# A change to a kernel

A Trainium2 kernel in Tile. Each change is traced through the code before it is run; then its result is given, and at the end why.

## The inputs

The reference program's inputs, by name, type and shape:

~~~text
x: float32 [128, 128, 256]
adj: int32 [128, 128, 128]
L0_gnn_W: float32 [256, 256]
L0_gnn_a_src: float32 [4, 64]
L0_gnn_a_dst: float32 [4, 64]
L1_gnn_weight: float32 [3, 256, 256]
L1_gnn_w_ih: float32 [768, 256]
L1_gnn_w_hh: float32 [768, 256]
L1_gnn_b_ih: float32 [768]
L1_gnn_b_hh: float32 [768]
L2_gnn_adj: float32 [1]
L2_gnn_weight: float32 [4, 256, 256]
L2_gnn_bias: float32 [256]
L3_gnn_W: float32 [256, 256]
L3_gnn_a: float32 [1, 512]
~~~

## The kernel

This version passes the check below.

~~~python
from contextlib import ExitStack
import concourse.bass as bass
import concourse.tile as tile
from concourse import mybir
from concourse.bass import ts
from concourse.masks import make_identity
from concourse._compat import with_exitstack
F32 = mybir.dt.float32
BF16 = mybir.dt.bfloat16
I32 = mybir.dt.int32
AF = mybir.ActivationFunctionType
ALU = mybir.AluOpType
AX = mybir.AxisListType
P = 128
N = 128
D = 256
C = D // P
H, F = 4, 64
L = 3
R = 4
Q = 32
G = 4
GATES, OTHERS = 4, 4
EPS = 1e-5
SLOPE = 0.2
NEG = -1e30
SEL = {"r": 0, "z": 1, "nh": 2, "ni": 2}
TERMS = {"r": {"h0", "h1", "a0", "a1"}, "z": {"h0", "h1", "a0", "a1"}, "nh": {"h0", "h1"}, "ni": {"a0", "a1"}}
AHEAD, BEHIND = 1, 1
STEPS = """
tttttttttttttttttttttttttttttttttttttttttttttttttttttttttttttttttttttttttttttttttttttttttttttttttttt
ttttttttttttttttttttlllhhhhhhhhhhhhhhhhhhhhhhhhhhhhhhhhhhhhhhhhhhhhhhhhhhhhhhhhhhhhhhhhhhhhhhhhhhhhh
hhhhhhhhhhhhhhhhhhhhhhhhhhhhhhhhhhhhhhhhhhhbbbbbbbbbbbbbbbbbbbbbbbbbbbbbbbbbbbbbbbbbbbbbbbbbbbbbbbbb
bbbbbbbbbbbbbbbbbbbbbbbbbbbbbbbbbbbbbbbbbbbbbbbbbbbbbbbbbbbbbbbbbbbbbbbbbbbbbbbbbbbbbbbbbbbbbbbbbbbb
bbbbbbbbbbbbbbbbbbbbbbbbbbbbbbbbbbbbbbbbbbbm
"""
LETTERS = {"b": ("b", 0), "h": ("h", 1), "l": ("l", 1), "m": ("l", 0), "t": ("t", -1)}
ORDER = [LETTERS[s] for s in STEPS if s in LETTERS]
@with_exitstack
def kernel_body(ctx: ExitStack, tc: tile.TileContext, a: dict, out: bass.AP):
    nc = tc.nc
    x, adj = a["x"], a["adj"]
    B = x.shape[0]
    NG = B // G
    cp = ctx.enter_context(tc.tile_pool(name="const", bufs=1))
    sp = ctx.enter_context(tc.tile_pool(name="work", bufs=1))
    dp = ctx.enter_context(tc.tile_pool(name="scratch", bufs=2, space=bass.MemoryType.DRAM))
    pp = ctx.enter_context(tc.tile_pool(name="psum", bufs=1, space=bass.MemoryType.PSUM))
    def bank(*shape, tag="ps"):
        t = pp.tile([P, 512], F32, tag=tag, name=tag, bufs=GATES if tag == "gate" else OTHERS)
        n = 1
        for s in shape:
            n *= s
        if len(shape) == 1:
            return t[:, :n]
        names = "abcd"[: len(shape)]
        sizes = {k: s for k, s in zip(names[1:], shape[1:])}
        return t[:, :n].rearrange(f"p ({' '.join(names)}) -> p {' '.join(names)}", **sizes)
    def matmul(ps, lhsT, rhs, start=True, stop=True):
        nc.tensor.matmul(ps, lhsT, rhs, start=start, stop=stop)
    def transpose(ps, src):
        nc.tensor.transpose(ps, src, ident)
    ident = cp.tile([P, P], F32, tag="ident", name="ident")
    make_identity(nc, ident)
    neghalf = cp.tile([P, G], F32, tag="neghalf", name="neghalf")
    nc.gpsimd.memset(neghalf, -0.5)
    negone = cp.tile([P, 1], F32, tag="negone", name="negone")
    nc.gpsimd.memset(negone, -1.0)
    unmet = cp.tile([P, NG], F32, tag="unmet", name="unmet")
    def squares(t, src):
        for b in range(P // Q):
            nc.sync.dma_start(
                t[ts(b, Q)].rearrange("r (i s) -> r i s", s=Q),
                src.rearrange("(i r) m -> r i m", r=Q)[:, :, ts(b, Q)],
            )
    def load_adj(st):
        st["adj"] = sp.tile([P, G, N], I32, tag="adj", name=f"adj_{st['g']}", bufs=5)
        nc.sync.dma_start(st["adj"], adj[st["graphs"]].rearrange("g n m -> n g m"))
    def load_rows(st):
        st["x0"] = sp.tile([P, G, D], F32, tag="x0", name=f"x0_{st['g']}")
        nc.sync.dma_start(st["x0"], x[st["graphs"]].rearrange("g n d -> n g d"))
    def load_x_squares(st):
        st["x0s"] = sp.tile([P, C, G * N], F32, tag="x0s", name=f"x0s_{st['g']}")
        for c in range(C):
            squares(st["x0s"][:, c, :], x[st["graphs"]].rearrange("g n d -> (g n) d")[:, ts(c, P)])
    def load_adj_squares(st):
        st["adj_s"] = sp.tile([P, G * N], I32, tag="adj_s", name=f"adj_s_{st['g']}")
        squares(st["adj_s"], adj[st["graphs"]].rearrange("g n m -> (g n) m"))
    def loads(st):
        for load in (load_x_squares, load_adj, load_rows, load_adj_squares):
            if st["g"] != 0 or load is load_adj_squares:
                load(st)
            yield
    def state(g):
        return {"g": g, "graphs": slice(g * G, (g + 1) * G), "relations": 1, "first": g == 0, "last": g == NG - 1}
    states = {0: state(0)}
    w0 = cp.tile([P, C, D + 2 * H], F32, tag="w0", name="w0")
    nc.sync.dma_start(w0[:, :, :D], a["L0_gnn_W"].rearrange("(c p) o -> p c o", p=P))
    vec = sp.tile([P, 4, D], F32, tag="y", name="vec", bufs=2)
    nc.sync.dma_start(vec[:, 0, :], a["L0_gnn_a_src"].rearrange("h f -> (h f)").partition_broadcast(P))
    nc.sync.dma_start(vec[:, 1, :], a["L0_gnn_a_dst"].rearrange("h f -> (h f)").partition_broadcast(P))
    load_x_squares(states[0])
    load_adj(states[0])
    w1 = []
    for l, tag in enumerate(("hr", "xb", "x3T")):
        w1.append(sp.tile([P, C, D], F32, tag=tag, name=f"w1_{l}"))
        nc.sync.dma_start(w1[l], a["L1_gnn_weight"][l].rearrange("(c p) o -> p c o", p=P))
    wih = []
    for e, tag in enumerate(("wh3", "x2")):
        wih.append(sp.tile([P, 3 * D], F32, tag=tag, name=f"wih_{e}"))
        nc.sync.dma_start(wih[e], a["L1_gnn_w_ih"][e * P : (e + 1) * P, :])
    load_rows(states[0])
    whh = cp.tile([P, C, 3 * D], F32, tag="whh", name="whh")
    nc.sync.dma_start(whh, a["L1_gnn_w_hh"].rearrange("(c p) o -> p c o", p=P))
    bih = cp.tile([P, 3 * C], F32, tag="bih", name="bih")
    nc.sync.dma_start(bih, a["L1_gnn_b_ih"])
    bhh = cp.tile([P, 3 * C], F32, tag="bhh", name="bhh")
    nc.sync.dma_start(bhh, a["L1_gnn_b_hh"])
    w3 = cp.tile([P, C, D + 2], F32, tag="w3", name="w3")
    nc.sync.dma_start(w3[:, :, :D], a["L3_gnn_W"].rearrange("(c p) o -> p c o", p=P))
    nc.sync.dma_start(vec[:, 2, :], a["L3_gnn_a"][0, :D].partition_broadcast(P))
    nc.sync.dma_start(vec[:, 3, :], a["L3_gnn_a"][0, D:].partition_broadcast(P))
    w2 = cp.tile([P, C, D], F32, tag="w2", name="w2")
    def load_w2(t, r):
        nc.sync.dma_start(t, a["L2_gnn_weight"][r].rearrange("(c p) o -> p c o", p=P))
        return t
    load_w2(w2, 0)
    b2 = cp.tile([P, D], F32, tag="b2", name="b2")
    nc.sync.dma_start(b2, a["L2_gnn_bias"].partition_broadcast(P))
    for i in range(4):
        for c in range(C):
            w, nh = (w0, H) if i < 2 else (w3, 1)
            prod = sp.tile([P, D], F32, tag="n", name=f"prod_{c}_{i}", bufs=2)
            nc.vector.tensor_mul(prod, w[:, c, :D], vec[:, i, :])
            lo = D + i % 2 * nh
            nc.vector.tensor_reduce(w[:, c, lo : lo + nh], prod.rearrange("p (h f) -> p h f", h=nh), AX.X, ALU.add)
    identb = cp.tile([P, P], BF16, tag="identb", name="identb")
    nc.vector.tensor_copy(identb, ident)
    picks = {}
    for S in (G * H, G):
        one = sp.tile([3 * S, S], F32, tag="pick", name=f"one_{S}", bufs=2)
        nc.vector.tensor_add(one, ident[: 3 * S, :S], ident[: 3 * S, S : 2 * S])
        nc.vector.tensor_add(one, one, ident[: 3 * S, 2 * S : 3 * S])
        picks[S] = cp.tile([3 * S, S, P], BF16, tag=f"pick{S}", name=f"pick_{S}")
        nc.vector.tensor_copy(picks[S], one.unsqueeze(2).to_broadcast([3 * S, S, P]))
    bhalf = cp.tile([P, 2 * C], F32, tag="bhalf", name="bhalf")
    nc.vector.tensor_add(bhalf, bih[:, : 2 * C], bhh[:, : 2 * C])
    nc.vector.tensor_scalar(bhalf, bhalf, 0.5, None, ALU.mult)
    bhn = cp.tile([P, C], F32, tag="bhn", name="bhn")
    nc.vector.tensor_scalar(bhn, bhh[:, 2 * C :], 0.5, None, ALU.mult)
    wc = cp.tile([P, L, C, 3 * D], F32, tag="wc", name="wc")
    def fold_weights():
        for l in range(L):
            w1T = sp.tile([P, C, D], F32, tag="agT", name=f"w1T_{l}", bufs=4)
            for e in range(C):
                ps = bank(C, P)
                for c in range(C):
                    transpose(ps[:, c, :], w1[l][:, c, ts(e, P)])
                nc.scalar.copy(w1T[:, e, :].rearrange("p (c d) -> p c d", c=C), ps)
            for c in range(C):
                for lo, hi in ((0, 512), (512, 3 * D)):
                    ps = bank(hi - lo)
                    for e in range(C):
                        matmul(ps, w1T[:, e, ts(c, P)], wih[e][:, lo:hi], start=e == 0, stop=e == C - 1)
                    nc.vector.tensor_copy(wc[:, l, c, lo:hi], ps)
    def to_dram(name, *parts):
        d = dp.tile([sum(part.shape[1] for part in parts) * P, P], F32, tag="turn", name=f"d_{name}", bufs=4)
        lo = 0
        for part in parts:
            hi = lo + part.shape[1] * P
            nc.sync.dma_start(d[lo:hi].rearrange("(k p) m -> p k m", p=P), part)
            lo = hi
        return d
    def from_dram(name, d):
        t = sp.tile([P, d.shape[0]], F32, tag="sq", name=f"sq_{name}", bufs=4)
        squares(t, d)
        return t
    def turn_rows(st, x, tag, name, bufs, by_pe):
        if by_pe:
            yield
            yield
            t = sp.tile([P, C, G * N], F32, tag=tag, name=name, bufs=bufs)
            for c in range(C):
                ps = bank(G, N)
                for g in range(G):
                    transpose(ps[:, g, :], x[:, g, ts(c, P)])
                nc.scalar.copy(t[:, c, :].rearrange("p (g n) -> p g n", g=G), ps)
        else:
            d = to_dram(name, *(x[:, :, ts(c, P)] for c in range(C)))
            yield
            s = from_dram(name, d)
            yield
            t = sp.tile([P, C, G * N], F32, tag=tag, name=name, bufs=bufs)
            nc.vector.transpose(t.rearrange("p c m -> p (c m)"), s)
        st[tag] = t
        yield
    def layernorm(y, st, name, bufs=1):
        g0 = st["g"]
        sums = sp.tile([P, G, 6], F32, tag="st", name=f"st_{name}_{g0}", bufs=2)
        mv = sp.tile([P, G, 2], F32, tag="mv", name=f"mv_{name}_{g0}", bufs=2)
        rs = sp.tile([P, G], F32, tag="rs", name=f"rs_{name}_{g0}", bufs=2)
        mr = sp.tile([P, G], F32, tag="mr", name=f"mr_{name}_{g0}", bufs=2)
        def half(k):
            for g in range(k, k + 2):
                nc.vector.bn_stats(sums[:, g, :], y[:, g, :])
        def rest():
            for g in range(G):
                nc.vector.bn_aggr(mv[:, g, :], sums[:, g, :])
            nc.vector.tensor_scalar(rs, mv[:, :, 1], EPS, None, ALU.add)
            nc.gpsimd.tensor_tensor(rs, rs, neghalf[:, :G], ALU.pow)
            yield
            nc.vector.scalar_tensor_tensor(mr, mv[:, :, 0], -1.0, rs, ALU.mult, ALU.mult)
            yield
            o = sp.tile([P, G, D], F32, tag=name, name=f"{name}_{g0}", bufs=bufs)
            for g in range(G):
                nc.scalar.activation(
                    o[:, g, :], y[:, g, :], AF.Identity, bias=mr[:, g : g + 1], scale=rs[:, g : g + 1]
                )
                if g % 2:
                    yield
            st[name] = o
        return half, rest
    def residual_elu_norm(y, xin, st, name, layer, bufs=1):
        g0 = st["g"]
        half, rest = layernorm(y, st, name, bufs)
        halves = [slice(k, k + 2) for k in range(0, G, 2)]
        ts_ = []
        for s in halves:
            t = sp.tile([P, 2, D], F32, tag="elu", name=f"elu_{layer}_{g0}_{s.start}", bufs=2)
            ts_.append(t)
            nc.vector.tensor_scalar(t, y[:, s], 0.0, None, ALU.min)
            yield
            nc.scalar.activation(t, t, AF.Exp)
            yield
        for s, t in zip(halves, ts_):
            nc.vector.scalar_tensor_tensor(t, y[:, s], 0.0, t, ALU.max, ALU.add)
            nc.vector.scalar_tensor_tensor(y[:, s], t, -1.0, xin[:, s], ALU.add, ALU.add)
            yield
            half(s.start)
            yield
        yield from rest()
    def softmax_unscaled(em, nm, den, cols):
        nc.vector.scalar_tensor_tensor(em, em, SLOPE, em, ALU.mult, ALU.max)
        nc.vector.tensor_reduce(nm[:, cols], em, AX.X, ALU.max, negate=True)
        yield
        for r, i in enumerate(range(cols.start, cols.stop)):
            nc.scalar.activation(
                em[:, r, :], em[:, r, :], AF.Exp, bias=nm[:, i : i + 1], accum_out=den[:, i : i + 1]
            )
            if r % 4 == 3:
                yield
    def as_rows(st, cols, name):
        h = cols.shape[2]
        t = sp.tile([P, 3, G, h], BF16, tag="split", name=f"split_{name}", bufs=2)
        r = sp.tile([P, G, h], F32, tag="rest", name=f"rest_{name}", bufs=2)
        nc.vector.tensor_copy(t[:, 0], cols)
        nc.vector.tensor_sub(r, cols, t[:, 0])
        nc.vector.tensor_copy(t[:, 1], r)
        nc.vector.tensor_sub(t[:, 2], r, t[:, 1])
        yield
        k = 3 * G * h
        ps = pp.tile([P, 1024], BF16, tag="ps", name="psb", bufs=OTHERS)[:k, :N]
        nc.tensor.transpose(ps, t.rearrange("p k g h -> p (k g h)"), identb)
        yield
        st["rows"] = sp.tile([k, N], BF16, tag="rows", name=f"rows_{name}", bufs=2)
        nc.scalar.copy(st["rows"], ps)
        yield
    def absent(adj_t, name):
        nbias = sp.tile([P, G, N], F32, tag="nbias", name=f"nbias_{name}", bufs=2)
        nc.vector.tensor_scalar(nbias, adj_t, 0.0, NEG, ALU.is_le, ALU.mult)
        return nbias
    def head(st):
        g0, adj_t = st["g"], st["adj"]
        by_pe = st["first"]
        xT = sp.tile([P, C, G * N], F32, tag="x0T", name=f"x0T_{g0}")
        nc.vector.transpose(xT.rearrange("p c m -> p (c m)"), st["x0s"].rearrange("p c m -> p (c m)"))
        yield
        nbias = absent(adj_t, f"0_{g0}")
        yield
        if st["relations"] < R:
            above = sp.tile([P, G, N], F32, tag="adj_T", name=f"above_{g0}")
            nc.scalar.activation(above, adj_t, AF.Relu, bias=negone, accum_out=unmet[:, g0 : g0 + 1])
        yield
        wh = sp.tile([P, G, D + 2 * H], F32, tag="wh0", name=f"wh0_{g0}")
        for g in range(G):
            ps = bank(D + 2 * H)
            for c in range(C):
                matmul(ps, xT[:, c, ts(g, N)], w0[:, c, :], start=c == 0, stop=c == C - 1)
            yield
            nc.scalar.copy(wh[:, g, :], ps)
            yield
        yield from as_rows(st, wh[:, :, D + H :], f"0_{g0}")
        rows = st["rows"]
        nm = sp.tile([P, G * H], F32, tag="nm", name=f"nm0_{g0}", bufs=2)
        den = sp.tile([P, G * H], F32, tag="den", name=f"den0_{g0}", bufs=2)
        ems = []
        for k in range(0, G, 2):
            em = sp.tile([P, 2, H, N], F32, tag="em", name=f"em0_{g0}_{k}", bufs=2)
            for g in range(k, k + 2):
                ps = bank(H, N)
                for h in range(H):
                    matmul(ps[:, h, :], picks[G * H][:, g * H + h, :], rows)
                yield
                for h in range(H):
                    nc.vector.scalar_tensor_tensor(
                        em[:, g - k, h, :], ps[:, h, :], wh[:, g, D + h : D + h + 1], nbias[:, g, :], ALU.add, ALU.add
                    )
                yield
            blocks = em.rearrange("p g h n -> p (g h) n")
            yield from softmax_unscaled(blocks, nm, den, slice(k * H, (k + 2) * H))
            ems.append(em if by_pe else to_dram(f"em0_{g0}_{k}", blocks))
            yield
        for i, k in enumerate(range(0, G, 2)):
            if not by_pe:
                ems[i] = from_dram(f"em0_{g0}_{k}", ems[i])
            yield
        y = sp.tile([P, G, D], F32, tag="y", name=f"y0_{g0}", bufs=2)
        nc.vector.reciprocal(den, den)
        yield
        for i, k in enumerate(range(0, G, 2)):
            aT = sp.tile([P, 2, H, N], F32, tag="aT", name=f"aT0_{g0}_{k}", bufs=2)
            if by_pe:
                for j in range(2):
                    ps = bank(H, N)
                    for h in range(H):
                        transpose(ps[:, h, :], ems[i][:, j, h, :])
                    nc.vector.tensor_copy(aT[:, j], ps)
            else:
                nc.vector.transpose(aT.rearrange("p g h n -> p (g h n)"), ems[i])
            yield
            cols = slice(k * H, (k + 2) * H)
            ps = bank(2, H, F)
            for j in range(2):
                for h in range(H):
                    matmul(ps[:, j, h, :], aT[:, j, h, :], wh[:, k + j, ts(h, F)])
            yield
            nc.vector.tensor_tensor(
                y[:, k : k + 2, :].rearrange("p g (h f) -> p (g h) f", h=H),
                ps.rearrange("p g h f -> p (g h) f"),
                den[:, cols].unsqueeze(2).to_broadcast([P, 2 * H, F]),
                ALU.mult,
            )
            yield
        yield from residual_elu_norm(y, st["x0"], st, "x1", "0", bufs=2)
        st["edge"] = sp.tile([P, G, N], F32, tag="edge", name=f"edge_{g0}", bufs=2)
        nc.vector.tensor_scalar(st["edge"], adj_t, 0.0, None, ALU.not_equal)
        yield
        yield from turn_rows(st, st["x1"], "hT", f"h0T_{g0}", 3, by_pe)
    def neighbours(src, edge, name, into, c):
        ps = bank(G, N)
        for g in range(G):
            matmul(ps[:, g, :], src[:, g, :], edge[:, g, :])
        yield
        into[c] = sp.tile([P, G * N], F32, tag="agT", name=name, bufs=4)
        nc.vector.tensor_copy(into[c], ps.rearrange("p g n -> p (g n)"))
        yield
    def body(st):
        g0, x1, edge, hT = st["g"], st["x1"], st["edge"], st["hT"]
        agT = {}
        for c in range(C):
            yield from neighbours(x1[:, :, ts(c, P)], edge, f"agT0{c}_{g0}", agT, c)
        turns = None
        for l in range(L):
            hn = sp.tile([P, C, G * N], F32, tag="hT", name=f"h{l + 1}T_{g0}", bufs=3)
            ag_next = {}
            def turn(c, hn=hn, into=ag_next, l=l):
                if l == L - 1:
                    return
                ps = bank(G, N)
                for g in range(G):
                    transpose(ps[:, g, :], hn[:, c, ts(g, N)])
                yield
                hN = sp.tile([P, G, N], F32, tag="hN", name=f"h{l + 1}N{c}_{g0}", bufs=2)
                nc.scalar.copy(hN, ps)
                yield
                yield from neighbours(hN, edge, f"agT{l + 1}{c}_{g0}", into, c)
            late = []
            for c in range(C):
                gate = {}
                n = sp.tile([P, G * N], F32, tag="n", name=f"n{l}{c}_{g0}", bufs=2)
                d = sp.tile([P, G * N], F32, tag="d", name=f"d{l}{c}_{g0}", bufs=2)
                def part(name, *terms, c=c, gate=gate, l=l, hT=hT, agT=agT):
                    fresh = name not in gate
                    if fresh:
                        gate[name] = bank(G * N, tag="gate"), {"h0", "h1", "a0", "a1"} & TERMS[name]
                    ps, left = gate[name]
                    for term in terms:
                        k = int(term[1])
                        w, v = (whh, hT[:, k, :]) if term[0] == "h" else (wc[:, l], agT[k])
                        left.remove(term)
                        matmul(ps, w[:, k, ts(SEL[name] * C + c, P)], v, start=fresh, stop=not left)
                        fresh = False
                def sigmoid(name, col, c=c, gate=gate, l=l):
                    t = sp.tile([P, G * N], F32, tag="rz", name=f"{name}{l}{c}_{g0}", bufs=3)
                    nc.scalar.activation(t, gate[name][0], AF.Tanh, bias=bhalf[:, col : col + 1], scale=0.5)
                    return t
                def new(c=c, gate=gate, n=n, sigmoid=sigmoid):
                    tr = sigmoid("r", c)
                    yield
                    nc.scalar.activation(n, gate["nh"][0], AF.Identity, bias=bhn[:, c : c + 1], scale=0.5)
                    yield
                    nc.vector.scalar_tensor_tensor(n, tr, 1.0, n, ALU.add, ALU.mult)
                    yield
                def new_rest(c=c, gate=gate, n=n, d=d, hT=hT):
                    nc.vector.tensor_add(n, n, gate["ni"][0])
                    yield
                    nc.scalar.activation(n, n, AF.Tanh, bias=bih[:, 2 * C + c : 2 * C + c + 1])
                    yield
                    nc.gpsimd.tensor_sub(d, hT[:, c, :], n)
                    yield
                def update(c=c, d=d, n=n, hn=hn, sigmoid=sigmoid):
                    tz = sigmoid("z", C + c)
                    yield
                    nc.vector.scalar_tensor_tensor(d, tz, 1.0, d, ALU.add, ALU.mult)
                    nc.vector.scalar_tensor_tensor(hn[:, c, :], d, 0.5, n, ALU.mult, ALU.add)
                    yield
                if c == 0 and l > 0:
                    part("r", "h0", "a0")
                    yield
                    part("nh", "h0")
                    part("ni", "a0")
                    yield
                    yield from late_update
                    part("z", "h0", "a0")
                    yield
                    turned = late_turn
                    next(turned)
                    yield
                    part("r", "h1")
                    part("nh", "h1")
                    yield
                    next(turned)
                    yield
                    part("z", "h1")
                    yield
                    next(turned)
                    yield
                    next(turned)
                    yield
                    part("r", "a1")
                    yield
                    yield from new()
                    part("ni", "a1")
                    yield
                    yield from new_rest()
                    part("z", "a1")
                    yield
                else:
                    part("r", "h0", "h1")
                    yield
                    if c > 0:
                        yield from late_update
                    part("r", "a0", "a1")
                    yield
                    turned = late_turn if c > 0 else iter(())
                    for _ in turned:
                        yield
                        break
                    part("nh", "h0", "h1")
                    yield
                    yield from new()
                    for _ in turned:
                        yield
                        break
                    part("ni", "a0", "a1")
                    yield
                    yield from new_rest()
                    yield from turned
                    part("z", "h0", "h1")
                    yield
                    part("z", "a0", "a1")
                    yield
                late_update, late_turn = update(), turn(c)
            hT, agT = hn, ag_next
        yield from late_update
        st["h"] = hT
    def tail(st):
        g0, x1, hT, adj_t, relations = st["g"], st["x1"], st["h"], st["adj"], st["relations"]
        y = sp.tile([P, G, D], F32, tag="y", name=f"y1_{g0}", bufs=2)
        for c in range(C):
            ps = bank(G, N)
            for g in range(G):
                transpose(ps[:, g, :], hT[:, c, ts(g, N)])
            yield
            nc.vector.tensor_add(y[:, :, ts(c, P)], ps, x1[:, :, ts(c, P)])
            yield
        half, rest = layernorm(y, st, "x2")
        for k in range(0, G, 2):
            half(k)
            yield
        yield from rest()
        x2 = st["x2"]
        xb = sp.tile([P, G, D], F32, tag="xb", name=f"xb_{g0}")
        for g in range(G):
            nc.gpsimd.tensor_add(xb[:, g, :], x2[:, g, :], b2)
        yield
        adj_T = sp.tile([P, G, N], I32, tag="adj_T", name=f"adj_T_{g0}")
        nc.vector.transpose(adj_T.rearrange("p g n -> p (g n)"), st["adj_s"])
        y = sp.tile([P, G, D], F32, tag="y", name=f"y2_{g0}", bufs=2)
        half, rest = layernorm(y, st, "x3", bufs=2)
        step = G // relations
        for k in range(0, G, step):
            rel = sp.tile([P, step, relations, N], F32, tag="rel", name=f"rel_{g0}_{k}")
            for r in range(relations):
                nc.vector.tensor_scalar(rel[:, :, r, :], adj_T[:, k : k + step, :], float(r + 1), None, ALU.is_equal)
            yield
            hr = sp.tile([P, C, step, relations, N], F32, tag="hr", name=f"hr_{g0}_{k}")
            for c in range(C):
                ps = bank(step, relations, N)
                for g in range(k, k + step):
                    matmul(ps[:, g - k], x2[:, g, ts(c, P)], rel[:, g - k])
                yield
                nc.scalar.copy(hr[:, c], ps)
                yield
            for pair in range(k, k + step, 2):
                graphs = range(pair, min(pair + 2, k + step))
                ps = bank(len(graphs), D)
                for i in graphs:
                    for r in range(relations):
                        w = w2 if r == 0 else load_w2(sp.tile([P, C, D], F32, tag="w2r", name=f"w2r_{r}_{i}"), r)
                        for c in range(C):
                            matmul(
                                ps[:, i - pair, :],
                                hr[:, c, i - k, r, :],
                                w[:, c, :],
                                start=r == 0 and c == 0,
                                stop=r == relations - 1 and c == C - 1,
                            )
                yield
                s = slice(graphs.start, graphs.stop)
                nc.vector.tensor_add(y[:, s, :], ps, xb[:, s, :])
                yield
        for k in range(0, G, 2):
            half(k)
            yield
        yield from rest()
        x3 = st["x3"]
        nbias = absent(adj_t, f"3_{g0}")
        yield
        yield from turn_rows(st, x3, "x3T", f"x3T_{g0}", 1, st["last"])
        xT = st["x3T"]
        wh = sp.tile([P, G, D + 2], F32, tag="wh3", name=f"wh3_{g0}")
        for g in range(G):
            ps = bank(D + 2)
            for c in range(C):
                matmul(ps, xT[:, c, ts(g, N)], w3[:, c, :], start=c == 0, stop=c == C - 1)
            yield
            nc.scalar.copy(wh[:, g, :], ps)
            yield
        yield from as_rows(st, wh[:, :, D + 1 :], f"3_{g0}")
        em = sp.tile([P, G, N], F32, tag="em3", name=f"em3_{g0}")
        nm = sp.tile([P, G], F32, tag="nm", name=f"nm3_{g0}", bufs=2)
        den = sp.tile([P, G], F32, tag="den", name=f"den3_{g0}", bufs=2)
        ps = bank(G, N)
        for g in range(G):
            matmul(ps[:, g, :], picks[G][:, g, :], st["rows"])
        yield
        for g in range(G):
            nc.vector.scalar_tensor_tensor(
                em[:, g, :], ps[:, g, :], wh[:, g, D : D + 1], nbias[:, g, :], ALU.add, ALU.add
            )
        yield
        yield from softmax_unscaled(em, nm, den, slice(0, G))
        nc.vector.reciprocal(den, den)
        yield
        aT = sp.tile([P, G, N], F32, tag="aT3", name=f"aT3_{g0}")
        ps = bank(G, N)
        for g in range(G):
            transpose(ps[:, g, :], em[:, g, :])
        yield
        nc.scalar.copy(aT, ps)
        yield
        y = sp.tile([P, G, D], F32, tag="y", name=f"y3_{g0}", bufs=2)
        for k in range(0, G, 2):
            ps = bank(2, D)
            for g in range(k, k + 2):
                matmul(ps[:, g - k, :], aT[:, g, :], wh[:, g, :D])
            yield
            nc.vector.tensor_tensor(
                y[:, k : k + 2, :], ps, den[:, k : k + 2].unsqueeze(2).to_broadcast([P, 2, D]), ALU.mult
            )
            yield
        yield from residual_elu_norm(y, x3, st, "o", "3")
        nc.sync.dma_start(out[st["graphs"]].rearrange("g n d -> n g d"), st["o"])
        yield
    running = {}
    def advance(which, g):
        if not 0 <= g < NG:
            return
        st = states.setdefault(g, state(g))
        if (which, g) not in running:
            running[which, g] = {"l": loads, "h": head, "b": body, "t": tail}[which](st)
        next(running[which, g], None)
    for p in range(-AHEAD, NG + BEHIND):
        if p == 0:
            fold_weights()
        for which, ahead in ORDER:
            advance(which, p + ahead)
    last = {}
    for i in nc.cur_bb.bb.instructions:
        if i.engine in last and i.opcode != "TilePoolBoundary":
            tc.add_manual_dep(
                i,
                last[i.engine].name,
                mybir.DependencyInfo(mybir.DependencyClass.NoSync, mybir.DependencyReason.DATA),
                reason="in the order written",
            )
        if i.opcode != "TilePoolBoundary":
            last[i.engine] = i
    total = sp.tile([P, 1], F32, tag="total", name="total")
    nc.vector.tensor_reduce(total, unmet, AX.X, ALU.add)
    ones = sp.tile([P, 1], F32, tag="ones", name="ones")
    nc.vector.memset(ones, 1.0)
    ps = bank(1)
    matmul(ps[:1, :], total, ones)
    again = sp.tile([1, 1], I32, tag="again", name="again")
    nc.vector.tensor_scalar(again, ps[:1, :], 0.0, None, ALU.is_gt)
    redo = nc.values_load(again[:1, :1], min_val=0, max_val=1)
    with tc.If(redo > 0):
        with tc.For_i(0, B, G) as first:
            graphs = bass.ds(first, G)
            st = {"g": "all", "graphs": graphs, "relations": R, "first": False, "last": False}
            for stage in (loads, head, body, tail):
                for _ in stage(st):
                    pass
_INS = [
    "x", "adj", "L0_gnn_W", "L0_gnn_a_src", "L0_gnn_a_dst", "L1_gnn_weight", "L1_gnn_w_ih", "L1_gnn_w_hh",
    "L1_gnn_b_ih", "L1_gnn_b_hh", "L2_gnn_weight", "L2_gnn_bias", "L3_gnn_W", "L3_gnn_a",
]
_OUT = ((128, 128, 256), "float32")
def kernel(**inputs):
    import numpy as _np
    import concourse.bacc as _bacc
    import concourse.tile as _tile
    from concourse import mybir as _mybir
    from concourse.bass_utils import run_bass_kernel_spmd as _run
    laid = {name: _np.asarray(inputs[name]) for name in _INS}
    for name in ("L1_gnn_w_ih", "L1_gnn_w_hh", "L3_gnn_W"):
        laid[name] = laid[name].T
    for name in ("L1_gnn_b_ih", "L1_gnn_b_hh"):
        laid[name] = laid[name].reshape(-1, P).T
    nc = _bacc.Bacc("TRN2", target_bir_lowering=False, num_devices=1)
    arrays, args = {}, {}
    for name in _INS:
        v = _np.ascontiguousarray(laid[name])
        arrays[f"in_{name}_dram"] = v
        args[name] = nc.dram_tensor(
            f"in_{name}_dram", v.shape, _mybir.dt.from_np(v.dtype), kind="ExternalInput"
        ).ap()
    shape, dtype = _OUT
    out = nc.dram_tensor("out_0_dram", shape, _mybir.dt.from_np(_np.dtype(dtype)), kind="ExternalOutput").ap()
    with _tile.TileContext(nc) as tc:
        kernel_body(tc, args, out)
    r = _run(nc, [arrays], core_ids=[0])
    return r.results[0]["out_0_dram"]
~~~

## The check

Each version is built for the chip and then run in the instruction-level simulator with its race detector on. The run must end, and the outputs must be finite and agree with the reference within bounds. A version can fail by a data race, a semaphore race, a deadlock, NaN or inf, wrong values, a read of memory that it has not written, or a refusal by the build. The simulator fills memory that was never written with NaN and refuses most reads of bytes that still belong to an earlier tile. Tile gives a tile its slot at its first write; tiles of one tag take their slots in the order in which the code first writes them, while other ready work may be reordered; a deadlock over slots is found when the kernel is built.

## Change 1, to the kernel above

~~~diff
--- before.py
+++ after.py
@@ -28,11 +28,9 @@
 TERMS = {"r": {"h0", "h1", "a0", "a1"}, "z": {"h0", "h1", "a0", "a1"}, "nh": {"h0", "h1"}, "ni": {"a0", "a1"}}
 AHEAD, BEHIND = 1, 1
 STEPS = """
-tttttttttttttttttttttttttttttttttttttttttttttttttttttttttttttttttttttttttttttttttttttttttttttttttttt
-ttttttttttttttttttttlllhhhhhhhhhhhhhhhhhhhhhhhhhhhhhhhhhhhhhhhhhhhhhhhhhhhhhhhhhhhhhhhhhhhhhhhhhhhhh
-hhhhhhhhhhhhhhhhhhhhhhhhhhhhhhhhhhhhhhhhhhhbbbbbbbbbbbbbbbbbbbbbbbbbbbbbbbbbbbbbbbbbbbbbbbbbbbbbbbbb
-bbbbbbbbbbbbbbbbbbbbbbbbbbbbbbbbbbbbbbbbbbbbbbbbbbbbbbbbbbbbbbbbbbbbbbbbbbbbbbbbbbbbbbbbbbbbbbbbbbbb
-bbbbbbbbbbbbbbbbbbbbbbbbbbbbbbbbbbbbbbbbbbbm
+tttttttttttttttttttttttttttttttttttttttttttttttttttttttttttttttttlllhhhhhhhhhhhhhhhhhhhhhhhhhhhhhhhh
+hhhhhhhhhhhhhhhhhhhhhhbbbbbbbbbbbbbbbbbbbbbbbbbbbbbbbbbbbbbbbbbbbbbbbbbbbbbbbbbbbbbbbbbbbbbbbbbbbbbb
+bbbbbbbbbbbbbbbbbbbbbbbbbbbbbbhm
 """
 LETTERS = {"b": ("b", 0), "h": ("h", 1), "l": ("l", 1), "m": ("l", 0), "t": ("t", -1)}
 ORDER = [LETTERS[s] for s in STEPS if s in LETTERS]
@@ -46,8 +44,12 @@
     sp = ctx.enter_context(tc.tile_pool(name="work", bufs=1))
     dp = ctx.enter_context(tc.tile_pool(name="scratch", bufs=2, space=bass.MemoryType.DRAM))
     pp = ctx.enter_context(tc.tile_pool(name="psum", bufs=1, space=bass.MemoryType.PSUM))
+    taken = {}
+    def ring(pool, shape, dtype, tag, name, bufs):
+        k = taken[tag] = (taken.get(tag, -1) + 1) % bufs
+        return pool.tile(shape, dtype, tag=f"{tag}_{k}", name=name, bufs=1)
     def bank(*shape, tag="ps"):
-        t = pp.tile([P, 512], F32, tag=tag, name=tag, bufs=GATES if tag == "gate" else OTHERS)
+        t = ring(pp, [P, 512], F32, tag, tag, GATES if tag == "gate" else OTHERS)
         n = 1
         for s in shape:
             n *= s
@@ -74,7 +76,7 @@
                 src.rearrange("(i r) m -> r i m", r=Q)[:, :, ts(b, Q)],
             )
     def load_adj(st):
-        st["adj"] = sp.tile([P, G, N], I32, tag="adj", name=f"adj_{st['g']}", bufs=5)
+        st["adj"] = ring(sp, [P, G, N], I32, "adj", f"adj_{st['g']}", 5)
         nc.sync.dma_start(st["adj"], adj[st["graphs"]].rearrange("g n m -> n g m"))
     def load_rows(st):
         st["x0"] = sp.tile([P, G, D], F32, tag="x0", name=f"x0_{st['g']}")
@@ -96,17 +98,17 @@
     states = {0: state(0)}
     w0 = cp.tile([P, C, D + 2 * H], F32, tag="w0", name="w0")
     nc.sync.dma_start(w0[:, :, :D], a["L0_gnn_W"].rearrange("(c p) o -> p c o", p=P))
-    vec = sp.tile([P, 4, D], F32, tag="y", name="vec", bufs=2)
+    vec = ring(sp, [P, 4, D], F32, "y", "vec", 2)
     nc.sync.dma_start(vec[:, 0, :], a["L0_gnn_a_src"].rearrange("h f -> (h f)").partition_broadcast(P))
     nc.sync.dma_start(vec[:, 1, :], a["L0_gnn_a_dst"].rearrange("h f -> (h f)").partition_broadcast(P))
     load_x_squares(states[0])
     load_adj(states[0])
     w1 = []
-    for l, tag in enumerate(("hr", "xb", "x3T")):
+    for l, tag in enumerate(("hr", "xb", "x3T_0")):
         w1.append(sp.tile([P, C, D], F32, tag=tag, name=f"w1_{l}"))
         nc.sync.dma_start(w1[l], a["L1_gnn_weight"][l].rearrange("(c p) o -> p c o", p=P))
     wih = []
-    for e, tag in enumerate(("wh3", "x2")):
+    for e, tag in enumerate(("wh3", "x2_0")):
         wih.append(sp.tile([P, 3 * D], F32, tag=tag, name=f"wih_{e}"))
         nc.sync.dma_start(wih[e], a["L1_gnn_w_ih"][e * P : (e + 1) * P, :])
     load_rows(states[0])
@@ -130,7 +132,7 @@
     for i in range(4):
         for c in range(C):
             w, nh = (w0, H) if i < 2 else (w3, 1)
-            prod = sp.tile([P, D], F32, tag="n", name=f"prod_{c}_{i}", bufs=2)
+            prod = ring(sp, [P, D], F32, "n", f"prod_{c}_{i}", 2)
             nc.vector.tensor_mul(prod, w[:, c, :D], vec[:, i, :])
             lo = D + i % 2 * nh
             nc.vector.tensor_reduce(w[:, c, lo : lo + nh], prod.rearrange("p (h f) -> p h f", h=nh), AX.X, ALU.add)
@@ -138,7 +140,7 @@
     nc.vector.tensor_copy(identb, ident)
     picks = {}
     for S in (G * H, G):
-        one = sp.tile([3 * S, S], F32, tag="pick", name=f"one_{S}", bufs=2)
+        one = ring(sp, [3 * S, S], F32, "pick", f"one_{S}", 2)
         nc.vector.tensor_add(one, ident[: 3 * S, :S], ident[: 3 * S, S : 2 * S])
         nc.vector.tensor_add(one, one, ident[: 3 * S, 2 * S : 3 * S])
         picks[S] = cp.tile([3 * S, S, P], BF16, tag=f"pick{S}", name=f"pick_{S}")
@@ -151,7 +153,7 @@
     wc = cp.tile([P, L, C, 3 * D], F32, tag="wc", name="wc")
     def fold_weights():
         for l in range(L):
-            w1T = sp.tile([P, C, D], F32, tag="agT", name=f"w1T_{l}", bufs=4)
+            w1T = ring(sp, [P, C, D], F32, "agT", f"w1T_{l}", 4)
             for e in range(C):
                 ps = bank(C, P)
                 for c in range(C):
@@ -164,7 +166,7 @@
                         matmul(ps, w1T[:, e, ts(c, P)], wih[e][:, lo:hi], start=e == 0, stop=e == C - 1)
                     nc.vector.tensor_copy(wc[:, l, c, lo:hi], ps)
     def to_dram(name, *parts):
-        d = dp.tile([sum(part.shape[1] for part in parts) * P, P], F32, tag="turn", name=f"d_{name}", bufs=4)
+        d = ring(dp, [sum(part.shape[1] for part in parts) * P, P], F32, "turn", f"d_{name}", 4)
         lo = 0
         for part in parts:
             hi = lo + part.shape[1] * P
@@ -172,14 +174,14 @@
             lo = hi
         return d
     def from_dram(name, d):
-        t = sp.tile([P, d.shape[0]], F32, tag="sq", name=f"sq_{name}", bufs=4)
+        t = ring(sp, [P, d.shape[0]], F32, "sq", f"sq_{name}", 4)
         squares(t, d)
         return t
     def turn_rows(st, x, tag, name, bufs, by_pe):
         if by_pe:
             yield
             yield
-            t = sp.tile([P, C, G * N], F32, tag=tag, name=name, bufs=bufs)
+            t = ring(sp, [P, C, G * N], F32, tag, name, bufs)
             for c in range(C):
                 ps = bank(G, N)
                 for g in range(G):
@@ -190,16 +192,16 @@
             yield
             s = from_dram(name, d)
             yield
-            t = sp.tile([P, C, G * N], F32, tag=tag, name=name, bufs=bufs)
+            t = ring(sp, [P, C, G * N], F32, tag, name, bufs)
             nc.vector.transpose(t.rearrange("p c m -> p (c m)"), s)
         st[tag] = t
         yield
     def layernorm(y, st, name, bufs=1):
         g0 = st["g"]
-        sums = sp.tile([P, G, 6], F32, tag="st", name=f"st_{name}_{g0}", bufs=2)
-        mv = sp.tile([P, G, 2], F32, tag="mv", name=f"mv_{name}_{g0}", bufs=2)
-        rs = sp.tile([P, G], F32, tag="rs", name=f"rs_{name}_{g0}", bufs=2)
-        mr = sp.tile([P, G], F32, tag="mr", name=f"mr_{name}_{g0}", bufs=2)
+        sums = ring(sp, [P, G, 6], F32, "st", f"st_{name}_{g0}", 4)
+        mv = ring(sp, [P, G, 2], F32, "mv", f"mv_{name}_{g0}", 4)
+        rs = ring(sp, [P, G], F32, "rs", f"rs_{name}_{g0}", 4)
+        mr = ring(sp, [P, G], F32, "mr", f"mr_{name}_{g0}", 4)
         def half(k):
             for g in range(k, k + 2):
                 nc.vector.bn_stats(sums[:, g, :], y[:, g, :])
@@ -211,7 +213,7 @@
             yield
             nc.vector.scalar_tensor_tensor(mr, mv[:, :, 0], -1.0, rs, ALU.mult, ALU.mult)
             yield
-            o = sp.tile([P, G, D], F32, tag=name, name=f"{name}_{g0}", bufs=bufs)
+            o = ring(sp, [P, G, D], F32, name, f"{name}_{g0}", bufs)
             for g in range(G):
                 nc.scalar.activation(
                     o[:, g, :], y[:, g, :], AF.Identity, bias=mr[:, g : g + 1], scale=rs[:, g : g + 1]
@@ -226,7 +228,7 @@
         halves = [slice(k, k + 2) for k in range(0, G, 2)]
         ts_ = []
         for s in halves:
-            t = sp.tile([P, 2, D], F32, tag="elu", name=f"elu_{layer}_{g0}_{s.start}", bufs=2)
+            t = ring(sp, [P, 2, D], F32, "elu", f"elu_{layer}_{g0}_{s.start}", 2)
             ts_.append(t)
             nc.vector.tensor_scalar(t, y[:, s], 0.0, None, ALU.min)
             yield
@@ -251,22 +253,22 @@
                 yield
     def as_rows(st, cols, name):
         h = cols.shape[2]
-        t = sp.tile([P, 3, G, h], BF16, tag="split", name=f"split_{name}", bufs=2)
-        r = sp.tile([P, G, h], F32, tag="rest", name=f"rest_{name}", bufs=2)
+        t = ring(sp, [P, 3, G, h], BF16, "split", f"split_{name}", 2)
+        r = ring(sp, [P, G, h], F32, "rest", f"rest_{name}", 2)
         nc.vector.tensor_copy(t[:, 0], cols)
         nc.vector.tensor_sub(r, cols, t[:, 0])
         nc.vector.tensor_copy(t[:, 1], r)
         nc.vector.tensor_sub(t[:, 2], r, t[:, 1])
         yield
         k = 3 * G * h
-        ps = pp.tile([P, 1024], BF16, tag="ps", name="psb", bufs=OTHERS)[:k, :N]
+        ps = ring(pp, [P, 1024], BF16, "ps", "psb", OTHERS)[:k, :N]
         nc.tensor.transpose(ps, t.rearrange("p k g h -> p (k g h)"), identb)
         yield
-        st["rows"] = sp.tile([k, N], BF16, tag="rows", name=f"rows_{name}", bufs=2)
+        st["rows"] = ring(sp, [k, N], BF16, "rows", f"rows_{name}", 2)
         nc.scalar.copy(st["rows"], ps)
         yield
     def absent(adj_t, name):
-        nbias = sp.tile([P, G, N], F32, tag="nbias", name=f"nbias_{name}", bufs=2)
+        nbias = ring(sp, [P, G, N], F32, "nbias", f"nbias_{name}", 2)
         nc.vector.tensor_scalar(nbias, adj_t, 0.0, NEG, ALU.is_le, ALU.mult)
         return nbias
     def head(st):
@@ -291,11 +293,11 @@
             yield
         yield from as_rows(st, wh[:, :, D + H :], f"0_{g0}")
         rows = st["rows"]
-        nm = sp.tile([P, G * H], F32, tag="nm", name=f"nm0_{g0}", bufs=2)
-        den = sp.tile([P, G * H], F32, tag="den", name=f"den0_{g0}", bufs=2)
+        nm = ring(sp, [P, G * H], F32, "nm0", f"nm0_{g0}", 2)
+        den = ring(sp, [P, G * H], F32, "den0", f"den0_{g0}", 2)
         ems = []
         for k in range(0, G, 2):
-            em = sp.tile([P, 2, H, N], F32, tag="em", name=f"em0_{g0}_{k}", bufs=2)
+            em = ring(sp, [P, 2, H, N], F32, "em", f"em0_{g0}_{k}", 2)
             for g in range(k, k + 2):
                 ps = bank(H, N)
                 for h in range(H):
@@ -314,11 +316,11 @@
             if not by_pe:
                 ems[i] = from_dram(f"em0_{g0}_{k}", ems[i])
             yield
-        y = sp.tile([P, G, D], F32, tag="y", name=f"y0_{g0}", bufs=2)
+        y = ring(sp, [P, G, D], F32, "y", f"y0_{g0}", 2)
         nc.vector.reciprocal(den, den)
         yield
         for i, k in enumerate(range(0, G, 2)):
-            aT = sp.tile([P, 2, H, N], F32, tag="aT", name=f"aT0_{g0}_{k}", bufs=2)
+            aT = ring(sp, [P, 2, H, N], F32, "aT", f"aT0_{g0}_{k}", 2)
             if by_pe:
                 for j in range(2):
                     ps = bank(H, N)
@@ -342,26 +344,26 @@
             )
             yield
         yield from residual_elu_norm(y, st["x0"], st, "x1", "0", bufs=2)
-        st["edge"] = sp.tile([P, G, N], F32, tag="edge", name=f"edge_{g0}", bufs=2)
+        st["edge"] = ring(sp, [P, G, N], F32, "edge", f"edge_{g0}", 2)
         nc.vector.tensor_scalar(st["edge"], adj_t, 0.0, None, ALU.not_equal)
         yield
-        yield from turn_rows(st, st["x1"], "hT", f"h0T_{g0}", 3, by_pe)
+        yield from turn_rows(st, st["x1"], "h0T", f"h0T_{g0}", 1, by_pe)
     def neighbours(src, edge, name, into, c):
         ps = bank(G, N)
         for g in range(G):
             matmul(ps[:, g, :], src[:, g, :], edge[:, g, :])
         yield
-        into[c] = sp.tile([P, G * N], F32, tag="agT", name=name, bufs=4)
+        into[c] = ring(sp, [P, G * N], F32, "agT", name, 4)
         nc.vector.tensor_copy(into[c], ps.rearrange("p g n -> p (g n)"))
         yield
     def body(st):
-        g0, x1, edge, hT = st["g"], st["x1"], st["edge"], st["hT"]
+        g0, x1, edge, hT = st["g"], st["x1"], st["edge"], st["h0T"]
         agT = {}
         for c in range(C):
             yield from neighbours(x1[:, :, ts(c, P)], edge, f"agT0{c}_{g0}", agT, c)
         turns = None
         for l in range(L):
-            hn = sp.tile([P, C, G * N], F32, tag="hT", name=f"h{l + 1}T_{g0}", bufs=3)
+            hn = ring(sp, [P, C, G * N], F32, "hT", f"h{l + 1}T_{g0}", 2)
             ag_next = {}
             def turn(c, hn=hn, into=ag_next, l=l):
                 if l == L - 1:
@@ -370,15 +372,15 @@
                 for g in range(G):
                     transpose(ps[:, g, :], hn[:, c, ts(g, N)])
                 yield
-                hN = sp.tile([P, G, N], F32, tag="hN", name=f"h{l + 1}N{c}_{g0}", bufs=2)
+                hN = ring(sp, [P, G, N], F32, "hN", f"h{l + 1}N{c}_{g0}", 2)
                 nc.scalar.copy(hN, ps)
                 yield
                 yield from neighbours(hN, edge, f"agT{l + 1}{c}_{g0}", into, c)
             late = []
             for c in range(C):
                 gate = {}
-                n = sp.tile([P, G * N], F32, tag="n", name=f"n{l}{c}_{g0}", bufs=2)
-                d = sp.tile([P, G * N], F32, tag="d", name=f"d{l}{c}_{g0}", bufs=2)
+                n = ring(sp, [P, G * N], F32, "n", f"n{l}{c}_{g0}", 2)
+                d = ring(sp, [P, G * N], F32, "d", f"d{l}{c}_{g0}", 2)
                 def part(name, *terms, c=c, gate=gate, l=l, hT=hT, agT=agT):
                     fresh = name not in gate
                     if fresh:
@@ -391,7 +393,7 @@
                         matmul(ps, w[:, k, ts(SEL[name] * C + c, P)], v, start=fresh, stop=not left)
                         fresh = False
                 def sigmoid(name, col, c=c, gate=gate, l=l):
-                    t = sp.tile([P, G * N], F32, tag="rz", name=f"{name}{l}{c}_{g0}", bufs=3)
+                    t = ring(sp, [P, G * N], F32, "rz", f"{name}{l}{c}_{g0}", 3)
                     nc.scalar.activation(t, gate[name][0], AF.Tanh, bias=bhalf[:, col : col + 1], scale=0.5)
                     return t
                 def new(c=c, gate=gate, n=n, sigmoid=sigmoid):
@@ -472,11 +474,11 @@
                     yield
                 late_update, late_turn = update(), turn(c)
             hT, agT = hn, ag_next
+        st["h"] = hT
         yield from late_update
-        st["h"] = hT
     def tail(st):
         g0, x1, hT, adj_t, relations = st["g"], st["x1"], st["h"], st["adj"], st["relations"]
-        y = sp.tile([P, G, D], F32, tag="y", name=f"y1_{g0}", bufs=2)
+        y = ring(sp, [P, G, D], F32, "y", f"y1_{g0}", 2)
         for c in range(C):
             ps = bank(G, N)
             for g in range(G):
@@ -496,7 +498,7 @@
         yield
         adj_T = sp.tile([P, G, N], I32, tag="adj_T", name=f"adj_T_{g0}")
         nc.vector.transpose(adj_T.rearrange("p g n -> p (g n)"), st["adj_s"])
-        y = sp.tile([P, G, D], F32, tag="y", name=f"y2_{g0}", bufs=2)
+        y = ring(sp, [P, G, D], F32, "y", f"y2_{g0}", 2)
         half, rest = layernorm(y, st, "x3", bufs=2)
         step = G // relations
         for k in range(0, G, step):
@@ -549,8 +551,8 @@
             yield
         yield from as_rows(st, wh[:, :, D + 1 :], f"3_{g0}")
         em = sp.tile([P, G, N], F32, tag="em3", name=f"em3_{g0}")
-        nm = sp.tile([P, G], F32, tag="nm", name=f"nm3_{g0}", bufs=2)
-        den = sp.tile([P, G], F32, tag="den", name=f"den3_{g0}", bufs=2)
+        nm = ring(sp, [P, G], F32, "nm3", f"nm3_{g0}", 2)
+        den = ring(sp, [P, G], F32, "den3", f"den3_{g0}", 2)
         ps = bank(G, N)
         for g in range(G):
             matmul(ps[:, g, :], picks[G][:, g, :], st["rows"])
@@ -570,7 +572,7 @@
         yield
         nc.scalar.copy(aT, ps)
         yield
-        y = sp.tile([P, G, D], F32, tag="y", name=f"y3_{g0}", bufs=2)
+        y = ring(sp, [P, G, D], F32, "y", f"y3_{g0}", 2)
         for k in range(0, G, 2):
             ps = bank(2, D)
             for g in range(k, k + 2):
~~~

### Trace

1. The hunks, in order.
- `STEPS`: shorter. Counted: 65 `t`, 3 `l`, 54 `h` (32 and 22), 108 `b` (78 and 30), then one `h` and one `m`.
- `ring(pool, ...)`: picks slot k at the `tile()` call and uses tag `{tag}_{k}` with `bufs=1`. `bank` uses it for `ps_0..3` and `gate_0..3`.
- `adj` (5), `y`, `n`, `pick`, `agT`, `turn`, `sq`, `elu`, `split`, `rest`, `rows`, `nbias`, `em`, `aT`, `edge`, `hN`, `d`, `rz`: moved to rings, same depths.
- `w1` borrows `x3T_0`; `wih` borrows `x2_0`.
- `st`, `mv`, `rs`, `mr`: depth 2 becomes 4. Layernorm outputs are ringed.
- `nm`, `den` split into `nm0`/`nm3`, `den0`/`den3`.
- `hT` (3) splits into `h0T` (1) and `hT` (2); body reads `st["h0T"]`.
- `st["h"] = hT` moves ahead of the last `late_update`.

2. Does 65 `t` finish a tail? A body or tail is advanced in one period only, so a missing step is never emitted. Relations = 1: c loop 4, halves 6, rest 10, `xb` 11, `rel` 12, `hr` 16, pairs 20, halves 22, rest 26, `nbias` 27, turn 30, `wh` 38, `as_rows` 41, matmul 42, em 43, softmax 45, reciprocal 46, transposes 47, copy 48, y 52, ELU and norm 64, output DMA 65. Step 65 issues the DMA before its yield. Exact, no slack.

3. Does 55 `h` finish a head? Transpose 1, `nbias` 2, `above` 3, `wh` 11, `as_rows` 14, two em blocks of 8 give 30, `from_dram` 32, reciprocal 33, two aT blocks of 3 give 39, ELU and norm 51, `edge` 52, `turn_rows` 55. Both `turn_rows` branches yield three times. `st[tag] = t` is set in step 55, the lone `h` after the body. Body p+1 reads `st["h0T"]` in period p+1, so the name exists.

4. Does 108 `b` finish a body? Neighbours 4. Layer 0: c=0 gives 12 and c=1 gives 18 (14 plus 4 from the turn). Layer 1: 20 and 18. Layer 2: 20 and 14, as `turn` returns at once for l = 2. That is 106. `update()` yields after the `z` tanh (107) and after the two vector operations (108). So step 108 emits the write of `hn[:, 1, :]`. The former place of `st["h"] = hT` needed step 109, which never comes; the moved line runs in step 107. Tail g starts in the next period, after both. The early assignment only binds a handle; the tail's transposes are written later than the update and Tile orders them.

5. Loads: `l` three times and `m` once make the four steps of `loads`. For g = 0 the first three load nothing because the prologue did; `m` at p = 0 loads `adj_s`. Tail 0 reads it at p = 1. Heads run for 0..31 from p = -1 to 30, tails to p = 32. Every column of `unmet` is written.

6. Can a one-slot tag deadlock? `h0T`: head(p+1) writes it in the `h` after all of body(p); body(p)'s reads (`part`, and `nc.gpsimd.tensor_sub(d, hT[:, c, :], n)` at l = 0) are earlier. The separated last `h` closes this.

7. `hT` with two slots: group 0 uses 0, 1, 0. h3T's first write to slot 0 is the layer 2, c=0 update, emitted inside layer 2, c=1. Its old holder h1T is last read in layer 1. Group 1 uses 1, 0, 1: slot 1 held h2T of group 0, finished in layer 2; slot 0 held h3T, read by tail 0 in the first steps of period 1, before body 1. Last periods repeat the pattern. Closed.

8. `gate`: each (l, c) opens r, nh, ni, z, hence slots 0, 1, 2, 3. At l > 0, c = 0, r, nh and ni open before `late_update`, but the old z sits in slot 3, and `part("z", ...)` comes after its reader. Old r, nh and ni were read by `new` and `new_rest`. Closed. `ps` never has four banks open; each is written right after its call and evacuated soon. Eight one-bank tags fill eight banks.

9. `agT`: `w1T` takes 0, 1, 2; body 0 takes 3, 0, 1, 2, 3, 0. While agT2 c0 is written in slot 3 (layer 1, c=1), agT0 is past. `n`: eight `prod` tiles end at slot 1, so the first `n` is slot 0; n(l, c) ends in the next unit's update, while its slot returns two units later. `d` likewise. `rz` holds at most one live tile in written order.

10. Tiles crossing blocks. `x1(p+1)` takes x1(p-1)'s slot, whose tail ran first in the period. `edge(p+1)` follows body(p-1). `adj` needs two of five. `sq` for h0T is written in `h` 54 and read in 55; body has no `sq`. `turn` takes four per steady period, each drained in the next steps. `y`: vec 0, y0 of group 0 slot 1, y0 of group 1 slot 0, then y1, y2, y3 in 1, 0, 1; y1 is finished before y3's write. Closed.

11. Borrowed names: the ring with depth 1 always yields `_0`, so `x3T_0` and `x2_0` really are shared. `w1` and `wih` are last read in `fold_weights` at p = 0; tail 0's `x2` comes at p = 1. `taken` shows no two keys meeting one tag: `em3`, `aT3`, `pick16`, `pick4` differ from `em_0`, `aT_0`, `pick_0`.

12. Space. Rounding per-partition sizes to 32 B, constants come to 38,048 B. The large and shared work tiles (sq 16,384; hT plus h0T 12,288; adj 10,240; y, em, aT, x1, x3, agT 8,192 each; the rest) come to 173,024 B. The former small tiles add 864, total 211,936. Growth: 2 × (96 + 32 + 32 + 32) = 384, `nm` and `den` 64 each, `pick` minus 32, so 480. New total 212,416 B. The Trainium skill's SBUF page puts the usable space at about 208 KiB. It fits with about 400 B, thin.

13. Redo path: loads, head, body and tail drain fully in sequence, the order of steps 6 to 10 without overlap; `st["h0T"]` and `st["h"]` are bound before use. The lifetimes begin and end inside the loop iteration. No operand changes engine or memory kind.

14. Weighing: the riskiest new access is the single `h0T` slot, closed by the `h` after the last `b`; next are the exact step counts, closed by 65, 55 and 108 with `st["h"]` moved. The thin space margin and a miscount remain. No fault was followed to a failure; the forecast is a pass.

Verdict before the run: it passes the check (chance of passing: 86 in 100).

### Result

The version passed the check.

## Why change 1 passed

A near version deadlocked:

~~~text
DeadlockException: Deadlock detected!
Tile h0T_1_607 (needed by I-608, InstStreamTranspose from kernel.py::198) is waiting for a slot of tag 'h0T_0' of pool 'work' (bufs=1); all of that tag's slots are held by h0T_0_333.
If the tiles on a line above must be live at the same time, raise bufs= for their tag or give some of them another tag.
  line 656, in kernel: with _tile.TileContext(nc) as tc:
~~~

From that version to this one:

~~~diff
--- before.py
+++ after.py
@@ -29,9 +29,7 @@
 AHEAD, BEHIND = 1, 1
 STEPS = """
-tttttttttttttttttttttttttttttttttttttttttttttttttttttttttttttttttttttttttttttttttttttttttttttttttttt
-ttttttttttttttttttttlllhhhhhhhhhhhhhhhhhhhhhhhhhhhhhhhhhhhhhhhhhhhhhhhhhhhhhhhhhhhhhhhhhhhhhhhhhhhhh
-hhhhhhhhhhhhhhhhhhhhhhhhhhhhhhhhhhhhhhhhhhhbbbbbbbbbbbbbbbbbbbbbbbbbbbbbbbbbbbbbbbbbbbbbbbbbbbbbbbbb
-bbbbbbbbbbbbbbbbbbbbbbbbbbbbbbbbbbbbbbbbbbbbbbbbbbbbbbbbbbbbbbbbbbbbbbbbbbbbbbbbbbbbbbbbbbbbbbbbbbbb
-bbbbbbbbbbbbbbbbbbbbbbbbbbbbbbbbbbbbbbbbbbbm
+tttttttttttttttttttttttttttttttttttttttttttttttttttttttttttttttttlllhhhhhhhhhhhhhhhhhhhhhhhhhhhhhhhh
+hhhhhhhhhhhhhhhhhhhhhhbbbbbbbbbbbbbbbbbbbbbbbbbbbbbbbbbbbbbbbbbbbbbbbbbbbbbbbbbbbbbbbbbbbbbbbbbbbbbb
+bbbbbbbbbbbbbbbbbbbbbbbbbbbbbbhm
 """
 LETTERS = {"b": ("b", 0), "h": ("h", 1), "l": ("l", 1), "m": ("l", 0), "t": ("t", -1)}
~~~

The riskiest place is `h0T`, which has one slot: `turn_rows(st, st["x1"], "h0T", f"h0T_{g0}", 1, by_pe)`. Body p reads group p's tile until the `part("z", "h0", "h1")` of layer 0, c = 1, which is written after `nc.gpsimd.tensor_sub(d, hT[:, c, :], n)`. Head p+1 writes the next one with `nc.vector.transpose` in its 55th and last step.

The new `STEPS` ends `hm`. Its first 54 `h` stop the head after `from_dram`, and the 55th comes after all 108 `b`. The transpose is therefore written after every read of the old tile.

The near version has the same one-slot tag but the old `STEPS`, where every `h` precedes every `b`. At p = 0, head 1 wrote `h0T_1` before body 0 had read `h0T_0`. The message says so: `h0T_1_607`, needed by an `InstStreamTranspose`, waits for tag `h0T_0`, held by `h0T_0_333`. The NoSync edges "in the order written" put body 0's later vector work behind that transpose, so the slot could not be freed.

The earlier kernel kept the same order safely because `hT` had `bufs=3` shared with the layers.

The rule comes from the code and the message: with one slot, and each engine kept in written order by NoSync edges, the new tile's first write must be written after every read of the old tile that depends on work behind that write.

The shorter step counts hold too: 65 `t`, 55 `h` and 108 `b` equal the stages' yields, and `st["h"] = hT` is bound in step 107.

On a chip. No chip run of this version is shown, and a pass in the simulator leaves that open.

The trace in hindsight. The forecast was right. Step 6 decided it: "The separated last `h` closes this", and the near version fails exactly where that letter is missing. Step 3 supplied the count of 55 that puts the transpose in the lone `h`.

The recounts agree: 65 tail yields, 55 head, 108 body; 38,048 B of constants, 173,024 B and 864 B of work tiles, growth 480 B, about 400 B left.

The pass settles for the build and the simulator the doubts left in step 14: the thin space margin and the step counts. Step 13's redo path rests on reading the code; whether the checked inputs entered it is not shown.

To carry over. When a shared ring is split so that one tag has a single slot, and the interleaving string changes too, find the step that first writes the next tile and check that it is written after the last read of the old one.
